# A change to a kernel

A Trainium2 kernel in raw Bass. Each change is traced through the code before it is run; then its result is given, and at the end why.

## The inputs

From the reference program:

~~~python
kernel_name = 'mk_gnn_preln_d2_gnn_r8_c8a63d'
~~~

The reference program's inputs, by name, type and shape:

~~~text
x: float32 [12500, 128]
src: int32 [400000]
dst: int32 [400000]
edge_type_8: int32 [400000]
edge_weight: float32 [400000]
L0_gnn_W1: float32 [257, 128]
L0_gnn_b1: float32 [128]
L0_gnn_W2: float32 [128, 128]
L0_gnn_b2: float32 [128]
L0_gnn_U1: float32 [256, 128]
L0_gnn_c1: float32 [128]
L0_gnn_U2: float32 [128, 128]
L0_gnn_c2: float32 [128]
L1_gnn_weight: float32 [4, 128, 128]
L1_gnn_w_comp: float32 [8, 4]
L1_gnn_root_weight: float32 [128, 128]
L1_gnn_bias: float32 [128]
~~~

## The kernel

This version passes the check below. Parts that the changes do not touch are left out, as marked.

~~~python
import concourse.bass as bass
from concourse import mybir
from contextlib import ExitStack
P = 128
GT = 4
GE = GT * P
GPI = 8
TPI = GT * GPI
PPI = GPI // 2
AHEAD = 5
HOT = 2
LOGW = 6
W = 1 << LOGW
GPL = 16
LEAD = 4
# ... lines 16 to 21 stand in the diff
def there(k):
    return not (isinstance(k, int) and k < 0)
def gnn(nc, x, dst, first, last, src_cols, dst_cols, next_cols, type_cols, w, W1, b1, W2, b2, U1, c1, U2, c2,
        basis, comp_t, root, bias, out, n_real):
    fp32, bf16, i32 = mybir.dt.float32, mybir.dt.bfloat16, mybir.dt.int32
    ALU, ACT, AX = mybir.AluOpType, mybir.ActivationFunctionType, mybir.AxisListType
    NP, D = x.shape
    NT = NP // P
    ET = src_cols.shape[1]
    EP = ET * P
    ITERS = ET // TPI
    NGRP = ITERS * GPI
    NPAIR = NGRP // 2
    NB, _, _ = basis.shape
    NR = comp_t.shape[1]
    CH = 7
    NCH = NT // CH
    CW = CH * P
    CA = 4 * P
    MP = 112
    MG = NGRP // MP
    HALF = 2 * GE
    EPS = 1e-5
    LOW = 3.0e38
    FAR = 2.0 ** 20
    assert NT % (2 * CH) == 0 and 7 * MG * GE // 2 <= NP and NGRP % MP == 0 and D == P and ITERS >= 3 and NCH >= 8
    p_tab = nc.dram_tensor("p_tab", (NP, D), fp32).ap()
    q_tab = nc.dram_tensor("q_tab", (NP + W, D), fp32).ap()
    h2_tab = nc.dram_tensor("h2_tab", (NP, D), fp32).ap()
    marks = nc.dram_tensor("marks", (2, EP), bf16).ap()
    relc_tab = nc.dram_tensor("relc_tab", (P, ET), bf16).ap()
    p_rows = p_tab.rearrange("(t p) d -> p t d", p=P)
    q_rows = q_tab[0:NP, :].rearrange("(t p) d -> p t d", p=P)
    h2_rows = h2_tab.rearrange("(t p) d -> p t d", p=P)
    x_rows = x.rearrange("(t p) d -> p t d", p=P)
    out_rows = out.rearrange("(t p) d -> p t d", p=P)
    ctx = ExitStack()
    def sem(name):
        return ctx.enter_context(nc.semaphore(name))
    def tensors(stack, tag=""):
        def sb(name, shape, dt):
            return stack.enter_context(nc.sbuf_tensor(name + tag, shape, dt))
        def ps(name, shape):
            return stack.enter_context(nc.psum_tensor(name + tag, shape, fp32))
        return sb, ps
# ... lines 67 to 72 left out
    def pairs(eng, step, lead=1):
        for i in range(lead):
            for u in range(2):
                step(i, u)
        with eng.Fori(lead, NCH // 2 - 1) as i:
# ... lines 78 to 81 left out
    def sweep(eng, step):
        for s in range(GPI):
            step(0, s)
        with eng.Fori(1, ITERS - 1) as i:
# ... lines 86 to 89 left out
    def marks_memory(work):
        n = MG * GE
        dI, pI = work[:, 0:n + 1].bitcast(i32), work[:, n:2 * n].bitcast(i32)
# ... lines 93 to 100 left out
    def marks_sync_store(sp, m, wide=False):
# ... lines 102 to 105 left out
    def marks_sync_cols(sp, m):
        dI, pI, cont, lowm, relb = m
        sp.dma_start(dI[:, 0:ET], dst_cols).then_inc(cols_loaded, 16)
        sp.dma_start(pI[:, 0:ET], next_cols).then_inc(next_loaded, 16)
    def marks_sync_end(sp, relc):
        sp.wait_ge(cols_step, 2)
        sp.dma_start(relc_tab, relc).then_inc(relc_stored, 16)
        sp.wait_ge(marks_stored, 32)
        sp.wait_ge(relc_stored, 16)
    def marks_vector(dve, m, wide=False):
# ... lines 116 to 119 left out
        base = g3(dI)[:, :, 0:1].to_broadcast([MP, MG, GE])
# ... lines 121 to 124 left out
        nc.vector.tensor_scalar(lowm, cont, -1.0, LOW, ALU.add, ALU.mult).then_inc(mark_step, 1)
        dve.wait_ge(shift_set, 1)
        nc.vector.scalar_tensor_tensor(out=g3(relb), in0=g3(dI), scalar=shift[0:MP, 0:1], in1=base,
                                       op0=ALU.add, op1=ALU.subtract).then_inc(mark_step, 1)
        if wide:
            dve.wait_ge(mark_step, 2)
            last = g3(dI)[:, :, GE - 1:GE].to_broadcast([MP, MG, GE])
            nc.vector.tensor_tensor(g3(cont), g3(dI), last, ALU.not_equal).then_inc(wide_step, 1)
            dve.wait_ge(wide_step, 1)
            nc.vector.tensor_scalar(cont, cont, FAR, W - 0.5, ALU.mult, ALU.add).then_inc(wide_step, 1)
# ... lines 135 to 137 left out
    def marks_vector_places(dve, m, base_b, relc):
        dcol, ncol = m[0][:, 0:ET], m[1][:, 0:ET]
        islast = m[2][:, 0:ET]
        g3 = lambda v: v.rearrange("p (g t) -> p g t", t=GT)
# ... lines 142 to 145 left out
        nc.vector.scalar_tensor_tensor(out=g3(relc), in0=g3(dcol), scalar=shift[:, 0:1],
                                       in1=base_b[:, :].unsqueeze(2).to_broadcast([P, NGRP, GT]),
                                       op0=ALU.add, op1=ALU.subtract).then_inc(cols_step, 1)
    def marks_vector_lasts(dve, m, relc, relL):
        dve.wait_ge(cols_step, 2)
        nc.vector.scalar_tensor_tensor(out=relL[:, :], in0=relc, scalar=1.0, in1=m[2][:, 0:ET],
                                       op0=ALU.add, op1=ALU.mult).then_inc(cols_step, 1)
        dve.wait_ge(cols_step, 3)
        nc.vector.tensor_scalar(relL[:, :], relL[:, :], -1.0, None, ALU.add).then_inc(cols_step, 1)
        dve.wait_ge(cols_step, 4)
    with ctx:
        keep, _ = tensors(ctx)
        aggT = keep("aggT", [P, NP + W], fp32)
        ident = keep("ident", [P, P], fp32)
        idx0 = keep("idx0", [P, ET], i32)
        win = keep("win", [1, NGRP], i32)
        lane = keep("lane", [P, W], fp32)
        pidx = keep("pidx", [P, 1], fp32)
        shift = keep("shift", [P, 1], fp32)
        npass = keep("npass", [1, 1], i32)
        work = aggT
# ... lines 167 to 179 left out
        hT = keep("hT", [P, NT * P], fp32)
        estack = ctx.enter_context(ExitStack())
        ekeep, _ = tensors(estack)
        relL = ekeep("relL", [P, ET], bf16)
        with ExitStack() as ph:
            sb, ps = tensors(ph)
# ... lines 186 to 196 left out
            psH = ps("psH", [P, 2, 1024])
            psP = ps("psP0", [P, 2, 1024])
# ... lines 199 to 216 left out
            with nc.Block() as block:
                @block.sync
                def _(sp):
# ... lines 220 to 225 left out
                    sp.dma_start(win[:, :], row(first)).then_inc(win_loaded, 16)
# ... lines 227 to 239 left out
                def _(pool):
# ... lines 241 to 244 left out
                    pool.iota(lane[:, :], pattern=[[1, W]], base=0, channel_multiplier=0,
# ... lines 246 to 250 left out
                def _(act):
# ... lines 252 to 255 left out
                    def norm(k):
# ... lines 257 to 259 left out
                        for t in range(CH):
                            ins = nc.scalar.activation(hn[:, k % 2, t, :], xa[:, k * CH + t, :], ACT.Relu,
                                                       bias=nmr[:, k % 2, t:t + 1], scale=rstd[:, k % 2, t:t + 1])
                        ins.then_inc(normed, 1)
                    def keep(k):
                        act.wait_ge(h_transposed, k + 1)
                        nc.scalar.activation(hT[:, k * CW:(k + 1) * CW], psH[:, k % 2, 0:CW], ACT.Copy).then_inc(h_kept, 1)
# ... lines 267 to 275 left out
                def _(pe):
                    pe.wait_ge(ident_ready, 1)
                    pe.wait_ge(w1_loaded, 16)
                    def turn(k):
# ... lines 280 to 282 left out
                        for t in range(CH):
                            ins = nc.tensor.transpose(psH[:, k % 2, t * P:(t + 1) * P], hn[:, k % 2, t, :], ident[:, :])
                        ins.then_inc(h_transposed, 1)
                    def project(k):
# ... lines 287 to 289 left out
                        for t in range(CH):
                            a = k * CW + t * P
                            ins = nc.tensor.matmul(psP[:, k % 2, t * P:(t + 1) * P], hT[:, a:a + P], w1a[:, :], start=True, stop=True)
                        ins.then_inc(p_done, 1)
# ... lines 294 to 299 left out
                def _(dve):
                    nc.vector.memset(epsc[:, :], EPS).then_inc(eps_ready, 1)
                    def moments(k):
                        dve.wait_ge(x_loaded[k], 16)
                        for t in range(CH):
                            ins = nc.vector.bn_stats(stat[:, k % 2, t, :], xa[:, k * CH + t, :])
                        ins.then_inc(stats_done, 1)
                        dve.wait_ge(stats_done, k + 1)
                        for t in range(CH):
                            ins = nc.vector.bn_aggr(mv[:, k % 2, t, :], stat[:, k % 2, t, :])
                        ins.then_inc(moments_done, 1)
                    def scale(k):
# ... lines 312 to 317 left out
                        nc.vector.scalar_tensor_tensor(out=nmr[:, k % 2, :], in0=mv[:, k % 2, :, 0], scalar=-1.0, in1=rstd[:, k % 2, :],
                                                       op0=ALU.mult, op1=ALU.mult).then_inc(scaled, 1)
# ... lines 320 to 372 left out
        def max_edges(tag, again, wide=False):
            WQ = W + wide
            with ExitStack() as ph:
                sb, ps = tensors(ph, tag)
# ... lines 377 to 380 left out
                R = sb("R", [P, 2, GE], fp32)
                O = sb("O", [P, 2, GE], fp32)
                E = sb("E", [P, 2, GT, W], fp32)
# ... lines 384 to 397 left out
                if opening:
                    w1b = sb("w1b", [P, D], fp32)
                    zrow = sb("zrow", [W, D], fp32)
                    relc = sb("relc", [P, ET], bf16)
# ... lines 402 to 406 left out
                with nc.Block() as block:
                    @block.sync
                    def _(sp):
                        if opening:
# ... lines 411 to 416 left out
                            sp.dma_start(q_tab[NP:NP + W, :], zrow[:, :]).then_inc(pad_stored, 16)
# ... lines 418 to 430 left out
                        def step(i, s):
                            k = GPI * i + s
                            if there(k - GPI):
                                sp.wait_ge(z_done, k - GPI + 1 + (s % 2 == 0))
                            sp.nop(nofuse=True)
                            r0 = sp.value_load(win[0:1, bass.ds(k, 1)], min_val=0, max_val=NP)
                            sp.dma_start(Qw[0:W, s, :], q_tab[bass.ds(r0, W), :]).then_inc(qwin_loaded[s], 16)
                            if wide:
                                r1 = sp.value_load(tail[0:1, bass.ds(k, 1)], min_val=0, max_val=NP)
                                sp.dma_start(Qw[W:WQ, s, :], q_tab[bass.ds(r1, 1), :]).then_inc(qwin_loaded[s], 16)
                            if s % 2 == 0:
                                h = s // 2
                                sp.dma_start(oh[WQ:WQ + 1, s:s + 2, :].rearrange("p a e -> p (a e)"),
                                             row(w)[:, bass.ds(k * GE, HALF)]).then_inc(wgt_loaded[h], 16)
                                if there(k - GPI):
                                    sp.wait_ge(scanned, k - GPI + 3)
                                    sp.nop(nofuse=True)
                                sp.dma_start(pl[:, h, :], marks[0, bass.ds(k * GE, HALF)].partition_broadcast(WQ)
                                             ).then_inc(places_loaded[h], 16)
                                sp.dma_start(mk[:, h, :], marks[1, bass.ds(k * GE, HALF)].partition_broadcast(P)
                                             ).then_inc(masks_loaded[h], 16)
# ... lines 452 to 458 left out
                        def step(i, s):
                            k = GPI * i + s
                            pool.wait_ge(idx_ready, k + 1)
                            pool.nop(nofuse=True)
                            if there(k - GPI):
                                pool.wait_ge(z_done, k - GPI + 1)
                                pool.nop(nofuse=True)
                            for j in range(GT):
                                pool.indirect_dma_start(G[:, s, j, :], None, p_tab,
                                                        bass.IndirectOffsetOnAxis(ap=idxs[:, s, j:j + 1], axis=0)
                                                        ).then_inc(gathered[s], 16)
                        sweep(pool, step)
                    @block.tensor
                    def _(pe):
                        if opening:
                            pe.wait_ge(w1b_loaded, 16)
                            for k in range(NCH):
                                if k >= 2:
                                    pe.wait_ge(q_copied, k - 1)
                                for t in range(CH):
                                    a = k * CW + t * P
                                    ins = nc.tensor.matmul(psQ[k % 2][:, t * P:(t + 1) * P], hT[:, a:a + P], w1b[:, :],
                                                           start=True, stop=True)
                                ins.then_inc(q_done, 1)
                        pe.wait_ge(consts_loaded, 48)
                        pe.wait_ge(w1c_loaded, 16 * GPI)
                        def z(i, s):
# ... lines 486 to 488 left out
                            pe.wait_ge(gathered[s], 16 * GT * (i + 1))
# ... lines 490 to 501 left out
                        def back(k, b):
# ... lines 503 to 505 left out
                            for j in range(GT):
                                ins = nc.tensor.transpose(psB[:, b, j * P:(j + 1) * P], R[:, b, j * P:(j + 1) * P], ident[:, :])
                            ins.then_inc(back_done, 1)
                        def pick(k, b):
# ... lines 510 to 512 left out
                            for j in range(GT):
                                ins = nc.tensor.matmul(psE[:, b, 0:W], O[:, b, j * P:(j + 1) * P], E[:, b, j, :],
                                                       start=j == 0, stop=j == GT - 1)
                            ins.then_inc(picked, 1)
                        def step(i, s):
                            k = GPI * i + s
                            z(i, s)
                            if there(k - 1):
                                msg(k - 1, (s + 1) % 2)
                            if there(k - 2):
                                back(k - 2, s % 2)
                            if there(k - 3):
                                pick(k - 3, (s + 1) % 2)
# ... lines 526 to 546 left out
                        def step(i, s):
                            k, b = GPI * i + s, s % 2
                            act.wait_ge(z_done, k + 1)
                            if there(k - 2):
                                act.wait_ge(msg_done, k - 1)
                            nc.scalar.activation(Z[:, b, :], psZ[:, b, :], ACT.Relu, bias=b1c[:, 0:1]).then_inc(relu_done, 1)
                        sweep(act, step)
                    @block.vector
                    def _(dve):
                        nc.vector.tensor_scalar(place[:, :], pidx[:, :], W - 0.5, None, ALU.min).then_inc(place_ready, 1)
                        nc.vector.memset(R[:, 1, :], 0.0).then_inc(scanned, 1)
                        def indices(i, s):
                            k = GPI * i + s
                            if there(k - GPI):
                                dve.wait_ge(gathered[s], 16 * GT * i)
                            nc.vector.tensor_copy(idxs[:, s, :], idx0[:, bass.ds(k * GT, GT)]).then_inc(idx_ready, 1)
# ... lines 563 to 569 left out
                        def scan(i, s):
# ... lines 571 to 576 left out
                            nc.vector.tensor_tensor_scan(R[:, b, :], mk[:, s // 2, b * GE:(b + 1) * GE], psM[:, b, :],
                                                         R[:, 1 - b, GE - 1:GE], ALU.add, ALU.max).then_inc(scanned, 1)
# ... lines 579 to 588 left out
                        def add(k, b):
                            dve.wait_ge(picked, k + 1)
                            after(dve, added, k)
                            dve.nop(nofuse=True)
                            r0 = dve.value_load(win[0:1, bass.ds(k, 1)], min_val=0, max_val=NP)
                            to = aggT[:, bass.ds(r0, W)]
                            nc.vector.tensor_tensor(to, psE[:, b, 0:W], to, ALU.add).then_inc(added, 1)
                        for s in range(AHEAD):
                            indices(0, s)
                        if opening:
# ... lines 599 to 603 left out
                            nc.vector.tensor_tensor(ends[:, :], ends[:, :], win[:, :], ALU.subtract).then_inc(pass_step, 1)
# ... lines 605 to 609 left out
                            nc.vector.tensor_scalar(npass[0:1, 0:1], npass[0:1, 0:1], 1.0, None, ALU.add).then_inc(pass_step, 1)
                            dve.wait_ge(pass_step, 4)
                        if not again:
                            nc.vector.memset(aggT[:, 0:NP + W], 0.0).then_inc(agg_zeroed, 1)
# ... lines 614 to 619 left out
                        def step(i, s):
                            k = GPI * i + s
                            if not (isinstance(k, int) and k + HOT >= NGRP):
                                onehot(i + (s + HOT) // GPI, (s + HOT) % GPI)
                            if not (isinstance(k, int) and k + AHEAD >= NGRP):
                                indices(i + (s + AHEAD) // GPI, (s + AHEAD) % GPI)
                            if there(k - 1):
                                scan(i - (s == 0), (s + GPI - 1) % GPI)
                            if there(k - 2):
                                picks(k - 2, s % 2)
                            if there(k - 3):
                                add(k - 3, (s + 1) % 2)
# ... lines 632 to 636 left out
                        add(NGRP - 2, 0)
                        add(NGRP - 1, 1)
        win_moved = sem("win_moved")
        def move_windows(tag, relL=None, wide=False):
            with ExitStack() as ph:
                sb, _ = tensors(ph, tag)
                if relL is None:
                    spare = hT
                    relL = sb("relLm", [P, ET], bf16)
                else:
                    spare = sb("spare", [P, 7 * MG * GE // 2], fp32)
                relc = sb("relcm", [P, ET], bf16)
                base_b = sb("basem", [P, NGRP], i32)
                m = marks_memory(spare[:, :])
                with nc.Block() as block:
                    @block.sync
                    def _(sp):
# ... lines 654 to 656 left out
                        marks_sync_end(sp, relc[:, :])
                    @block.vector
                    def _(dve):
                        step = 0 if wide else W
                        nc.vector.tensor_scalar(win[0:1, :], win[0:1, :], float(step), float(NP), ALU.add, ALU.min).then_inc(win_moved, 1)
                        nc.vector.tensor_scalar(shift[:, :], shift[:, :], -float(step), None, ALU.add).then_inc(shift_set, 1)
                        marks_vector(dve, m, wide)
                        marks_vector_places(dve, m, base_b, relc[:, :])
                        marks_vector_lasts(dve, m, relc[:, :], relL)
        def enter():
            for eng in (nc.sync, nc.gpsimd, nc.tensor, nc.scalar, nc.vector):
                eng.nop(nofuse=True)
        def passes():
            return nc.values_load(npass[0:1, 0:1], min_val=1, max_val=NP // W + 1)
        max_edges("", False)
        more = passes()
        with nc.If(more > 1):
# ... lines 674 to 677 left out
            with nc.Fori(1, more):
# ... lines 679 to 685 left out
        with ExitStack() as ph:
            sb, ps = tensors(ph)
# ... lines 688 to 703 left out
            psA = ps("psA", [P, 1024])
            psY = ps("psY", [P, 1024])
            psX = ps("psX", [P, 1024])
            psR = ps("psR", [P, 1024])
# ... lines 708 to 731 left out
            with nc.Block() as block:
                @block.sync
                def _(sp):
                    for to, frm in loads:
                        sp.dma_start(to, frm).then_inc(wts_loaded, 16)
                    sp.dma_start(xa[:, 0:2 * CH, :], x_rows[:, 0:2 * CH, :]).then_inc(x_first, 16)
                    sp.dma_start(xa[:, 2 * CH:NT, :], x_rows[:, 2 * CH:NT, :]).then_inc(x_again, 16)
                    def step(i, u):
                        k = 2 * i + u
                        sp.wait_ge(h2_rowed, k + 1)
                        sp.dma_start(h2_rows[:, bass.ds(k * CH, CH), :],
                                     hr2[:, u, :].rearrange("p (t d) -> p t d", t=CH)).then_inc(h2_stored[u], 16)
# ... lines 744 to 747 left out
                def _(pe):
                    pe.wait_ge(wts_loaded, 16 * len(loads))
                    def first_layer(k):
                        after(pe, y1_relu, k)
                        for a, n in ((0, CA), (CA, CW - CA)):
                            nc.tensor.matmul(psY[:, a:a + n], u1[:, 0, :], hT[:, bass.ds(k * CW + a, n)], start=True, stop=False)
                            ins = nc.tensor.matmul(psY[:, a:a + n], u1[:, 1, :], aggT[:, bass.ds(k * CW + a, n)], start=False, stop=True)
                        ins.then_inc(y1_done, 1)
                    def second_layer(k):
                        pe.wait_ge(y1_relu, k + 1)
                        after(pe, x1_added, k)
                        for t in range(CH):
                            ins = nc.tensor.matmul(psX[:, t * P:(t + 1) * P], y1[:, t * P:(t + 1) * P], u2[:, :],
                                                   start=True, stop=True)
                        ins.then_inc(y2_done, 1)
                    def turn(k, u):
                        pe.wait_ge(normed2, k + 1)
                        after(pe, h2_relu, k)
                        for t in range(CH):
                            ins = nc.tensor.transpose(psA[:, t * P:(t + 1) * P], hn2[:, u, t, :], ident[:, :])
                        ins.then_inc(h2_transposed, 1)
                    def root_term(k):
                        pe.wait_ge(h2_relu, k + 1)
                        after(pe, root_kept, k)
                        for a, n in ((0, CA), (CA, CW - CA)):
                            ins = nc.tensor.matmul(psR[:, a:a + n], rootw[:, :], hs2[:, a:a + n], start=True, stop=True)
                        ins.then_inc(root_done, 1)
                    def step(i, u):
                        k = 2 * i + u
                        first_layer(k)
                        if there(k - 3):
                            root_term(k - 3)
                        second_layer(k)
                        if there(k - 2):
                            turn(k - 2, u)
# ... lines 783 to 789 left out
                def _(act):
                    act.wait_ge(wts_loaded, 16 * len(loads))
                    act.wait_ge(epsd_ready, 1)
                    def update(k):
                        act.wait_ge(y1_done, k + 1)
                        after(act, y2_done, k)
                        nc.scalar.activation(y1[:, :], psY[:, 0:CW], ACT.Relu, bias=c1c[:, 0:1]).then_inc(y1_relu, 1)
                    def square(k, u):
                        act.wait_ge(centered2, k + 1)
                        after(act, xvar2_done, k)
                        nc.scalar.activation(sq2[:, :], flat(hn2[:, u, :, :]), ACT.Square).then_inc(squared2, 1)
                    def deviation(k):
                        act.wait_ge(xvar2_done, k + 1)
                        after(act, rs2_done, k)
                        nc.scalar.activation(std2[:, :], xvar2[:, :], ACT.Sqrt, bias=epsd[:, 0:1], scale=1.0 / D).then_inc(std2_done, 1)
                    def relu(k, u, n):
                        act.wait_ge(h2_transposed, k + 1)
                        after(act, root_done, k)
                        nc.scalar.activation(hs2[:, :], psA[:, 0:CW], ACT.Relu).then_inc(h2_relu, 1)
                        after(act, h2_stored[u], 16 * n)
                        nc.scalar.activation(hr2[:, u, :], flat(hn2[:, u, :, :]), ACT.Relu).then_inc(h2_rowed, 1)
                    def keep_root(k):
                        act.wait_ge(root_done, k + 1)
                        nc.scalar.activation(aggT[:, bass.ds(k * CW, CW)], psR[:, 0:CW], ACT.Identity,
                                             bias=biasc[:, 0:1]).then_inc(root_kept, 1)
                    def step(i, u):
                        k = 2 * i + u
                        update(k)
                        if there(k - 1):
                            square(k - 1, 1 - u)
                        if there(k - 3):
                            keep_root(k - 3)
                        if there(k - 1):
                            deviation(k - 1)
                        if there(k - 2):
                            relu(k - 2, u, i - 1)
# ... lines 826 to 833 left out
                @block.vector
                def _(dve):
                    nc.vector.memset(epsd[:, :], EPS).then_inc(epsd_ready, 1)
                    nc.vector.memset(aggT[:, NP:NP + W], 0.0)
                    dve.wait_ge(wts_loaded, 16 * len(loads))
                    dve.wait_ge(x_first, 16)
                    def update(k, u):
                        xc = xa[:, bass.ds(k * CH, CH), :]
                        dve.wait_ge(y2_done, k + 1)
                        nc.vector.tensor_tensor(xc, psX[:, 0:CW].rearrange("p (t d) -> p t d", t=CH), xc, ALU.add).then_inc(x1_added, 1)
                        dve.wait_ge(x1_added, k + 1)
                        nc.vector.tensor_tensor(xc, xc, c2b[:, :].unsqueeze(1).to_broadcast([P, CH, D]), ALU.add).then_inc(x1_done, 1)
                        dve.wait_ge(x1_done, k + 1)
                        dve.nop(nofuse=True)
                        nc.vector.tensor_reduce(xsum2[:, :], xc, AX.X, ALU.add).then_inc(xsum2_done, 1)
                        dve.wait_ge(xsum2_done, k + 1)
                        if there(k - 2):
                            dve.wait_ge(h2_transposed, k - 1)
                            dve.wait_ge(h2_rowed, k - 1)
                        nc.vector.scalar_tensor_tensor(out=hn2[:, u, :, :], in0=xsum2[:, :].unsqueeze(2).to_broadcast([P, CH, D]),
                                                       scalar=-1.0 / D, in1=xc, op0=ALU.mult, op1=ALU.add).then_inc(centered2, 1)
                    def scale(k, u):
                        dve.wait_ge(std2_done, k + 1)
                        nc.vector.reciprocal(rs2[:, :], std2[:, :]).then_inc(rs2_done, 1)
                        dve.wait_ge(rs2_done, k + 1)
                        nc.vector.tensor_tensor(hn2[:, u, :, :], hn2[:, u, :, :], rs2[:, :].unsqueeze(2).to_broadcast([P, CH, D]),
                                                ALU.mult).then_inc(normed2, 1)
                    def variance(k):
                        dve.wait_ge(squared2, k + 1)
                        nc.vector.tensor_reduce(xvar2[:, :], sq2[:, :].rearrange("p (t d) -> p t d", t=CH), AX.X,
                                                ALU.add).then_inc(xvar2_done, 1)
                    def step(i, u):
                        k = 2 * i + u
                        update(k, u)
                        if there(k - 1):
                            scale(k - 1, 1 - u)
                        variance(k)
                        if isinstance(k, int) and k == 1:
                            dve.wait_ge(x_again, 16)
                    pairs(dve, step)
# ... lines 874 to 879 stand in the diff
        coef_step = sem("coef_step")
        hot_ready = sem("hot_ready")
        sel_ready = sem("sel_ready")
# ... lines 883 to 908 stand in the diff
                thot = sb("thot", [P, TPI, NR], fp32)
# ... lines 910 to 927 stand in the diff
                                  allow_small_or_imprecise_dtypes=True).then_inc(l1_iota, 1)
                        def step(i, q):
                            p = PPL * i + q
                            if q % QUAD == 0:
                                pool.wait_ge(l1_idx_ready, (PPL // QUAD) * i + q // QUAD + 1)
                                pool.nop(nofuse=True)
                            if there(p - PPL):
                                pool.wait_ge(pair_done, p - PPL + 1)
                                pool.nop(nofuse=True)
                            for s in range(2 * q, 2 * q + 2):
                                for j in range(GT):
                                    pool.indirect_dma_start(G[:, s, j, :], None, h2_tab,
                                                            bass.IndirectOffsetOnAxis(ap=idxs[:, s, j:j + 1], axis=0)
                                                            ).then_inc(l1_gathered[q], 16)
# ... lines 942 to 988 stand in the diff
                            if there(p - PPL):
                                for n in range(q, q + QUAD):
                                    dve.wait_ge(l1_gathered[n], 16 * 2 * GT * i)
# ... lines 992 to 1000 stand in the diff
                            for b in range(NB):
                                ins = nc.vector.tensor_tensor(tprod[:, :, b, :], thot[:, :, :],
                                                              compb[:, b, :].unsqueeze(1).to_broadcast([P, TPI, NR]), ALU.mult)
                            ins.then_inc(coef_step, 1)
                            dve.wait_ge(coef_step, 2 * n + 1)
# ... lines 1006 to 1033 stand in the diff
                            p = PPL * i + q
# ... lines 1035 to 1048 stand in the diff
            enter()
            clear(mark_sems)
            with nc.Block() as block:
                @block.sync
                def _(sp):
                    sp.dma_start(win[:, :], row(first)).then_inc(win_reset, 16)
                @block.vector
                def _(dve):
                    dve.wait_ge(win_reset, 16)
                    nc.vector.tensor_scalar(win[0:1, :], win[0:1, :], -float(W), None, ALU.add).then_inc(win_moved, 1)
                    nc.vector.memset(shift[:, :], float(W)).then_inc(win_moved, 1)
            move_windows("_b")
        nc.end_ifs()
        sum_edges("")
        more = passes()
        with nc.If(more > 1):
            enter()
            with nc.Fori(1, more):
                clear(mark_sems + sum_sems)
                move_windows("_c")
                sum_edges("_c")
        nc.end_ifs()
        with ExitStack() as ph:
            sb, ps = tensors(ph)
            ra = sb("ra", [P, 2, CW], fp32)
            psT = ps("psT", [P, 2, 1024])
            ra_done = sem("ra_done")
            ra_transposed = sem("ra_transposed")
            x2_done = sem("x2_done")
            out_stored = sem("out_stored")
            with nc.Block() as block:
                @block.scalar
                def _(act):
                    def step(i, u):
                        k = 2 * i + u
                        if there(k - 2):
                            act.wait_ge(ra_transposed, k - 1)
                        nc.scalar.activation(ra[:, u, :], aggT[:, bass.ds(k * CW, CW)], ACT.Relu).then_inc(ra_done, 1)
                    pairs(act, step)
                @block.tensor
                def _(pe):
                    def step(i, u):
                        k = 2 * i + u
                        pe.wait_ge(ra_done, k + 1)
                        if there(k - 2):
                            pe.wait_ge(x2_done, k - 1)
                        for t in range(CH):
                            ins = nc.tensor.transpose(psT[:, u, t * P:(t + 1) * P], ra[:, u, t * P:(t + 1) * P], ident[:, :])
                        ins.then_inc(ra_transposed, 1)
                    pairs(pe, step)
                @block.vector
                def _(dve):
                    def step(i, u):
                        k = 2 * i + u
                        dve.wait_ge(ra_transposed, k + 1)
                        xc = xa[:, bass.ds(k * CH, CH), :]
                        nc.vector.tensor_tensor(xc, psT[:, u, 0:CW].rearrange("p (t d) -> p t d", t=CH), xc, ALU.add).then_inc(x2_done, 1)
                    pairs(dve, step)
                @block.sync
                def _(sp):
                    def step(i, u):
                        k = 2 * i + u
                        sp.wait_ge(x2_done, k + 1)
                        sp.dma_start(out_rows[:, bass.ds(k * CH, CH), :], xa[:, bass.ds(k * CH, CH), :]).then_inc(out_stored, 16)
                    pairs(sp, step)
                    sp.wait_ge(out_stored, 16 * NCH)
_INS = ['x', 'dst', 'first', 'last', 'src_cols', 'dst_cols', 'next_cols', 'type_cols', 'w', 'W1', 'b1', 'W2', 'b2', 'U1', 'c1',
        'U2', 'c2', 'basis', 'comp_t', 'root', 'bias']
def kernel(x, src, dst, edge_type_8, edge_weight, L0_gnn_W1, L0_gnn_b1, L0_gnn_W2, L0_gnn_b2, L0_gnn_U1, L0_gnn_c1,
# ... lines 1118 to 1125 left out
    e_pad = -(-e // (TPI * P)) * TPI * P
# ... lines 1127 to 1132 left out
    ins = {
        'x': np.pad(x, ((0, n_pad - n), (0, 0))), 'dst': np.pad(dst_pad, (1, 0), constant_values=-1),
        'first': dst_pad[::GE], 'last': dst_pad[GE - 1::GE], 'src_cols': columns(padded(src, 0)), 'dst_cols': columns(dst_pad),
        'next_cols': columns(np.pad(dst_pad, (0, 1), constant_values=-1)[1:]), 'type_cols': columns(padded(kind, 0)),
# ... lines 1137 to 1142 left out
    for name in _INS:
        a = np.ascontiguousarray(ins[name])
# ... lines 1145 to 1150 left out
~~~

## The check

Each version is built for the chip and then run in the instruction-level simulator with its race detector on. The run must end, and the outputs must be finite and agree with the reference within bounds. A version can fail by a data race, a semaphore race, a deadlock, NaN or inf, wrong values, a read of memory that it has not written, or a refusal by the build. The simulator fills memory that was never written with NaN and refuses most reads of bytes that still belong to an earlier tile.

## Change 1, to the kernel above

~~~diff
--- before.py
+++ after.py
@@ -16,6 +16,8 @@
 PPL = GPL // 2
 QUAD = 2
 BANKS = 4
+OCT = 4
+BEHIND = 11
 def after(eng, sem, n):
     if not (isinstance(n, int) and n <= 0):
         eng.wait_ge(sem, n)
@@ -874,6 +876,7 @@
                     scale(NCH - 1, 1)
         l1_consts = sem("l1_consts")
         l1_iota = sem("l1_iota")
+        kinds_loaded = [sem(f"kinds_loaded{n}") for n in range(2)]
         l1_idx_ready = sem("l1_idx_ready")
         l1_gathered = [sem(f"l1_gathered{n}") for n in range(PPL)]
         types_hot = sem("types_hot")
@@ -883,26 +886,29 @@
         pair_done = sem("pair_done")
         sums_copied = sem("sums_copied")
         l1_added = sem("l1_added")
-        sum_sems = [l1_consts, l1_iota, l1_idx_ready, *l1_gathered, types_hot, coef_step, hot_ready, sel_ready, pair_done,
+        sum_sems = [l1_consts, l1_iota, *kinds_loaded, l1_idx_ready, *l1_gathered, types_hot, coef_step, hot_ready, sel_ready, pair_done,
                     sums_copied, l1_added]
         def sum_edges(tag):
             with ExitStack() as ph:
                 sb, ps = tensors(ph, tag)
                 L1I = NGRP // GPL
                 GN, SN = GPL * GT * D, 2 * 2 * GT * NB * W
+                NOCT = NPAIR // OCT
                 assert NGRP % GPL == 0 and L1I >= 3 and GN + SN <= NT * P
                 G = hT[:, 0:GN].rearrange("p (s j d) -> p s j d", s=GPL, j=GT)
-                S = hT[:, GN:GN + SN].rearrange("p (c t b w) -> p c t b w", c=2, t=2 * GT, b=NB)
-                def rounds(eng, step):
-                    for q in range(PPL):
-                        step(0, q)
-                    with eng.Fori(1, L1I - 1) as i:
+                S = [hT[:, GN:GN + SN].rearrange("p (c t b w) -> p c t b w", c=2, t=2 * GT, b=NB),
+                     sb("S", [P, 2, 2 * GT, NB, W], fp32)]
+                def rounds(eng, step, lead=1):
+                    for i in range(lead):
+                        for q in range(PPL):
+                            step(i, q)
+                    with eng.Fori(lead, L1I - 1) as i:
                         for q in range(PPL):
                             step(i, q)
                     for q in range(PPL):
                         step(L1I - 1, q)
-                typ = sb("typ", [P, ET], i32)
-                relc = sb("relc1", [P, ET], bf16)
+                typ = sb("typ", [P, 2, TPI], i32)
+                relc = sb("relc1", [P, 2, TPI], bf16)
                 V = sb("V", [P, NB, D], fp32)
                 compb = sb("compb", [P, NB, NR], fp32)
                 rel_no = sb("rel_no", [P, NR], fp32)
@@ -910,18 +916,25 @@
                 tprod = sb("tprod", [P, TPI, NB, NR], fp32)
                 coef = sb("coef", [P, TPI, NB], fp32)
                 hot = sb("hot", [P, 2, 2 * GT, W], fp32)
-                A = sb("A", [P, 2, 2, NB, W], fp32)
+                A = sb("A", [P, 2, NB, OCT, 2 * W], fp32)
                 idxs = sb("idxs1", [P, GPL, GT], i32)
                 psA = ps("psA1", [P, BANKS, 2 * NB * W])
-                psV = ps("psV1", [P, BANKS, 512])
+                psV = ps("psV1", [P, 2, OCT * 2 * W])
                 with nc.Block() as block:
                     @block.sync
                     def _(sp):
                         sp.dma_start(V[:, :, :], basis.rearrange("b i o -> i b o")).then_inc(l1_consts, 16)
                         for b in range(NB):
                             sp.dma_start(compb[:, b, :], comp_t[b, :].partition_broadcast(P)).then_inc(l1_consts, 16)
-                        sp.dma_start(relc[:, :], relc_tab).then_inc(l1_consts, 16)
-                        sp.dma_start(typ[:, :], type_cols).then_inc(l1_consts, 16)
+                        def step(i, q):
+                            if q % OCT == 0:
+                                c, n = q // OCT, 2 * i + q // OCT
+                                if there(n - 2):
+                                    sp.wait_ge(hot_ready, OCT * (n - 2) + OCT)
+                                    sp.nop(nofuse=True)
+                                sp.dma_start(typ[:, c, :], type_cols[:, bass.ds(n * TPI, TPI)]).then_inc(kinds_loaded[c], 16)
+                                sp.dma_start(relc[:, c, :], relc_tab[:, bass.ds(n * TPI, TPI)]).then_inc(kinds_loaded[c], 16)
+                        rounds(sp, step)
                     @block.gpsimd
                     def _(pool):
                         pool.iota(rel_no[:, :], pattern=[[1, NR]], base=0, channel_multiplier=0,
@@ -942,47 +955,45 @@
                         rounds(pool, step)
                     @block.tensor
                     def _(pe):
-                        pe.wait_ge(l1_consts, 16 * (NB + 3))
+                        pe.wait_ge(l1_consts, 16 * (NB + 1))
                         def sums(i, q):
                             p, b = PPL * i + q, q % BANKS
                             if there(p - BANKS):
                                 pe.wait_ge(sums_copied, p - BANKS + 1)
+                            pe.wait_ge(sel_ready, p + 1)
                             pe.wait_ge(l1_gathered[q], 16 * 2 * GT * (i + 1))
                             for u in range(2):
-                                pe.wait_ge(sel_ready, 2 * p + u + 1)
                                 for j in range(GT):
                                     ins = nc.tensor.matmul(psA[:, b, u * NB * W:(u + 1) * NB * W], G[:, 2 * q + u, j, :],
-                                                           S[:, q % 2, u * GT + j, :, :].rearrange("p b w -> p (b w)"),
+                                                           S[q // 2 % 2][:, q % 2, u * GT + j, :, :].rearrange("p b w -> p (b w)"),
                                                            start=u + j == 0, stop=u * GT + j == 2 * GT - 1)
                             return ins
-                        def bases(p, b):
-                            pe.wait_ge(sums_copied, p + 1)
-                            if there(p - BANKS):
-                                pe.wait_ge(l1_added, 2 * (p - BANKS) + 2)
+                        def bases(c):
                             for n in range(NB):
-                                ins = nc.tensor.matmul(psV[:, b, 0:2 * W].rearrange("p (u w) -> p u w", u=2), V[:, n, :],
-                                                       A[:, b % 2, :, n, :], start=n == 0, stop=n == NB - 1)
+                                ins = nc.tensor.matmul(psV[:, c, :], V[:, n, :], A[:, c, n, :, :].rearrange("p o w -> p (o w)"),
+                                                       start=n == 0, stop=n == NB - 1)
                             return ins
                         def step(i, q):
                             p = PPL * i + q
                             ins = sums(i, q)
-                            if there(p - 2):
-                                ins = bases(p - 2, (q + BANKS - 2) % BANKS)
+                            if q % OCT == OCT - 1 and there(p - 2 * OCT + 1):
+                                ins = bases((q // OCT + 1) % 2)
                             ins.then_inc(pair_done, 1)
                         rounds(pe, step)
-                        bases(NPAIR - 2, BANKS - 2).then_inc(pair_done, 1)
-                        bases(NPAIR - 1, BANKS - 1).then_inc(pair_done, 1)
+                        pe.wait_ge(sums_copied, NPAIR)
+                        bases((NOCT - 1) % 2).then_inc(pair_done, 1)
                     @block.scalar
                     def _(act):
                         def step(i, q):
                             p = PPL * i + q
                             act.wait_ge(pair_done, p + 1)
-                            nc.scalar.activation(A[:, q % 2, :, :, :].rearrange("p u b w -> p (u b w)"), psA[:, q % BANKS, :],
+                            nc.scalar.activation(A[:, q // OCT, :, q % OCT, :].rearrange("p b (u w) -> p b u w", u=2),
+                                                 psA[:, q % BANKS, :].rearrange("p (u b w) -> p b u w", u=2, b=NB),
                                                  ACT.Copy).then_inc(sums_copied, 1)
                         rounds(act, step)
                     @block.vector
                     def _(dve):
-                        dve.wait_ge(l1_consts, 16 * (NB + 3))
+                        dve.wait_ge(l1_consts, 16 * (NB + 1))
                         dve.wait_ge(l1_iota, 1)
                         def indices(i, q):
                             p = PPL * i + q
@@ -992,9 +1003,10 @@
                             dve.nop(nofuse=True)
                             nc.vector.tensor_copy(idxs[:, 2 * q:2 * (q + QUAD), :].rearrange("p s j -> p (s j)"),
                                                   idx0[:, bass.ds(p * 2 * GT, QUAD * 2 * GT)]).then_inc(l1_idx_ready, 1)
-                        def coefs(n):
-                            dve.nop(nofuse=True)
-                            nc.vector.tensor_tensor(thot[:, :, :], typ[:, bass.ds(n * TPI, TPI)].unsqueeze(2).to_broadcast([P, TPI, NR]),
+                        def coefs(i, c):
+                            n = 2 * i + c
+                            dve.wait_ge(kinds_loaded[c], 32 * (i + 1))
+                            nc.vector.tensor_tensor(thot[:, :, :], typ[:, c, :].unsqueeze(2).to_broadcast([P, TPI, NR]),
                                                     rel_no[:, :].unsqueeze(1).to_broadcast([P, TPI, NR]),
                                                     ALU.is_equal).then_inc(types_hot, 1)
                             dve.wait_ge(types_hot, n + 1)
@@ -1006,28 +1018,31 @@
                             nc.vector.tensor_reduce(coef[:, :, :], tprod[:, :, :, :], AX.X, ALU.add).then_inc(coef_step, 1)
                         def select(i, q):
                             p = PPL * i + q
+                            c, t = q // PPI, q % PPI * 2 * GT
                             if there(p - 2):
-                                dve.wait_ge(pair_done, p - 1)
+                                dve.wait_ge(sel_ready, p - 1)
                             nc.vector.tensor_tensor(hot[:, q % 2, :, :], lane[:, :].unsqueeze(1).to_broadcast([P, 2 * GT, W]),
-                                                    relc[:, bass.ds(p * 2 * GT, 2 * GT)].unsqueeze(2).to_broadcast([P, 2 * GT, W]),
+                                                    relc[:, c, t:t + 2 * GT].unsqueeze(2).to_broadcast([P, 2 * GT, W]),
                                                     ALU.is_equal).then_inc(hot_ready, 1)
                             dve.wait_ge(hot_ready, p + 1)
-                            dve.wait_ge(coef_step, 2 * (2 * i + q // PPI) + 2)
+                            dve.wait_ge(coef_step, 2 * (2 * i + c) + 2)
+                            if there(p - 4):
+                                dve.wait_ge(pair_done, p - 3)
                             for u in range(2):
-                                t, c = u * GT, (q % PPI * 2 + u) * GT
-                                nc.vector.tensor_tensor(S[:, q % 2, t:t + GT, :, :],
-                                                        hot[:, q % 2, t:t + GT, :].unsqueeze(2).to_broadcast([P, GT, NB, W]),
-                                                        coef[:, c:c + GT, :].unsqueeze(3).to_broadcast([P, GT, NB, W]),
-                                                        ALU.mult).then_inc(sel_ready, 1)
-                        def add(p, b):
-                            dve.wait_ge(pair_done, p + 3)
-                            for u in range(2):
-                                k = 2 * p + u
-                                after(dve, l1_added, k)
-                                dve.nop(nofuse=True)
-                                r0 = dve.value_load(win[0:1, bass.ds(k, 1)], min_val=0, max_val=NP)
-                                to = aggT[:, bass.ds(r0, W)]
-                                nc.vector.tensor_tensor(to, psV[:, b, u * W:(u + 1) * W], to, ALU.add).then_inc(l1_added, 1)
+                                a = u * GT
+                                ins = nc.vector.tensor_tensor(S[q // 2 % 2][:, q % 2, a:a + GT, :, :],
+                                                              hot[:, q % 2, a:a + GT, :].unsqueeze(2).to_broadcast([P, GT, NB, W]),
+                                                              coef[:, t + a:t + a + GT, :].unsqueeze(3).to_broadcast([P, GT, NB, W]),
+                                                              ALU.mult)
+                            ins.then_inc(sel_ready, 1)
+                        def add(k, o, g):
+                            dve.wait_ge(pair_done, OCT * (o + 2))
+                            after(dve, l1_added, k)
+                            dve.nop(nofuse=True)
+                            r0 = dve.value_load(win[0:1, bass.ds(k, 1)], min_val=0, max_val=NP)
+                            to = aggT[:, bass.ds(r0, W)]
+                            c = (o if isinstance(o, int) else g // 8) % 2
+                            nc.vector.tensor_tensor(to, psV[:, c, g % 8 * W:(g % 8 + 1) * W], to, ALU.add).then_inc(l1_added, 1)
                         for q in range(0, LEAD, QUAD):
                             indices(0, q)
                         def step(i, q):
@@ -1035,14 +1050,17 @@
                             if q % QUAD == 0 and not (isinstance(p, int) and p + LEAD >= NPAIR):
                                 indices(i + (q + LEAD) // PPL, (q + LEAD) % PPL)
                             if q % PPI == 0:
-                                coefs(2 * i + q // PPI)
+                                coefs(i, q // PPI)
                             select(i, q)
-                            if there(p - 3):
-                                add(p - 3, (q + BANKS - 3) % BANKS)
-                        rounds(dve, step)
-                        add(NPAIR - 3, BANKS - 3)
-                        add(NPAIR - 2, BANKS - 2)
-                        add(NPAIR - 1, BANKS - 1)
+                            if there(p - BEHIND):
+                                g = 2 * (q - BEHIND) + 2 * GPL
+                                for u in range(2):
+                                    add(2 * (p - BEHIND) + u, 2 * i + (g + u) // 8 - 4, g + u)
+                        rounds(dve, step, 2)
+                        for k in range(2 * (NPAIR - BEHIND), NGRP):
+                            if k // 8 == NOCT - 1:
+                                dve.wait_ge(pair_done, NPAIR + 1)
+                            add(k, min(k // 8, NOCT - 2), k)
         win_reset = sem("win_reset")
         more = passes()
         with nc.If(more > 1):
~~~

### Trace

1. Hunks in order.
 - Constants `OCT = 4` and `BEHIND = 11` are added.
 - Semaphores `kinds_loaded[0..1]` are added and joined to `sum_sems`.
 - `S` becomes two tensors, the old `hT` part and a new SBUF one. `rounds` takes `lead`. `typ` and `relc` shrink to `[P, 2, TPI]`.
 - `A` becomes `[P, 2, NB, OCT, 2W]`. `psV` becomes two slots of 512 fp32.
 - sync: streams `typ` and `relc`.
 - tensor: waits on `l1_consts`, one `sel_ready` per pair, and `bases` once per octet.
 - scalar: new layout of the copy into `A`.
 - vector: `coefs(i, c)`, `select` waits, `add(k, o, g)`.
 - vector tail: `rounds(dve, step, 2)` and a tail loop over `k`.

2. Constants. PPL = 8, PPI = 4, GT = 4, TPI = 32, W = 64. One pair is 2 groups and one octet is 4 pairs, or 8 groups. NPAIR = 8·L1I and NOCT = 2·L1I, which is even. psA slots hold 2·NB·64 fp32; with NB = 4 that is 512, one bank each, so 4 + 2 = 6 banks of 8. Each `bases` output is 4·2·64 = 512 fp32, exactly one bank, which is legal.

3. Streaming. Octet n = 2i + c loads columns 32n to 32n+31, and NOCT·32 = ET. Reuse waits for `hot_ready` ≥ 4(n-2)+4, so all four `hot` reads of octet n-2 are complete. The `typ` read of n-2 came before them and was waited for through `types_hot`. The vector engine waits `kinds_loaded[c]` ≥ 32(i+1). Two DMAs of 16 make 32, and the next two on that semaphore are issued only after this wait has passed, so no increments mix. `relc_tab` was stored under `sp.wait_ge(relc_stored, 16)`. `l1_consts` now receives 1 + NB DMAs, matching `16 * (NB + 1)`. Closed.

4. `select` and S. Slot = (q//2%2, q%2), so p = 0..3 use four distinct slots and p = 4 returns to the first. The write waits `pair_done` ≥ p-3, which marks the sums of pair p-4 finished. For `hot`, pair p overwrites the slot read by p-2, behind `sel_ready` ≥ p-1. Only the u = 1 multiply increments; the Trainium skill's VectorE page says an op starts after the previous pipe empties, and the queue is strict FIFO, so u = 0 has landed too. Indices: t = (q%4)·8 reaches 24, and t+8 = 32 fits `relc` and `coef`. Closed.

5. `A` copy. psA is ordered (u b w), and the output `A[:, q//4, :, q%4, :]` is viewed as b u w on both sides, so values match. `bases` for octet o runs at p = 4o+7: p = 7 gives c = (1+1)%2 = 0 for octet 0, and p = 11 (q = 3) gives c = 1 for octet 1. Is the copied data ready, with the `sums_copied` wait gone from `bases`? `sums` at p = 7 waits `sums_copied` ≥ 4, which covers pairs 0..3. In general 4o+4 is waited for. Overwrite of `A[c]` by octet o+2 starts at p = 4o+8 and waits `pair_done` ≥ 4o+9, beyond the 4o+8 that the last bases matmul supplies. Closed.

6. psV reuse, with the `l1_added` wait removed. `bases` of octet o overwrites octet o-2. It follows `sums(4o+7)`, which waits `sel_ready` ≥ 4o+8. Before `select(4o+7)` the vector stream has done step 4o+6, whose adds reach k = 2(4o+6-11)+1 = 8o-9. The last group of octet o-2 is 8(o-2)+7 = 8o-9. The bound is exact and the vector queue is in order, so the overwrite is ordered.

7. Adds in the rounds. First add: i = 1, q = 3, p = 11, g = 2(3-11)+32 = 16, k = 0, o = 2+2-4 = 0. It waits `pair_done` ≥ 8, the increment on octet 0's bases. Middle: i = 2, q = 0, p = 16, g = 10, k = 10, o = 4+1-4 = 1, symbolic. The column slot is 10%8 = 2 and c = 10//8%2 = 1, correct for octet 1. It waits ≥ 12, reached with pair 11, already selected; no deadlock. Lead 2 makes p = 8..10 integers, so their adds are skipped rightly.

8. Tail. The last step covers k up to 2(NPAIR-12)+1, and the loop takes k from NGRP-22 to NGRP-1. For k//8 = NOCT-1 the wait `pair_done` ≥ NPAIR+1 is supplied by `bases((NOCT - 1) % 2).then_inc(pair_done, 1)`, after `sums_copied` = NPAIR. That `bases` writes slot (NOCT-1)%2 = 1. Which slot does the add read? The call is `add(k, min(k // 8, NOCT - 2), k)`, so o = NOCT-2, an integer. Then `c = (o if isinstance(o, int) else g // 8) % 2` takes o, giving (NOCT-2)%2 = 0. The `g // 8` branch, which would give 1, is not used. So the last 8 groups read psV slot 0, holding octet NOCT-2.

9. Consequence. Groups NGRP-8 to NGRP-1 add the sums of groups NGRP-16 to NGRP-9 into their own windows, and their own sums in slot 1 are never read. The values are finite, written, and ordered by the waits. Are these groups mere padding? `e_pad = -(-e // (TPI * P)) * TPI * P` rounds to 4096 edges, exactly 8 groups, so for any e > 0 the last octet holds at least one real edge. Even with few real edges, its windows receive a foreign octet's nonzero sums. `aggT` then passes through ReLU into the output rows of the last nodes.

10. Gathers. `G` reuse waits `pair_done` ≥ p-7, still after the sums of p-8; `indices` runs LEAD = 4 pairs ahead, one more than any wait in `select` needs. The gather side holds.

11. Space. S adds 16384 B and A adds 12288 B. The streamed `typ` and `relc` return 6·ET - 384 B. Some tensors (among lines 679 to 703) are not printed, so no total is formed here; a refusal remains possible but unshown.

12. Weighing. Synchronisation of the new octet scheme closes everywhere, with exact margins in steps 5 and 6. The slot choice in the tail is wrong on every schedule. Provided the build accepts the memory, the run should end with finite output that disagrees with the reference in the nodes of the last windows.

Verdict before the run: it gives wrong values (chance of passing: 4 in 100).

### Result

The version failed with a data race.

~~~text
PsumBankConflict: PSUM bank conflict (core 0): PE WRITE(psV1) and the earlier DVE READ(psV1) both use PSUM bank 5, partitions 0-31, and nothing orders them: the earlier instruction is DVE instruction #7785 and engine PE is only synchronized with DVE instructions through #7777.
Prior Instruction I-12928 : DVE TensorTensor out=[dt.float32@aggT_set:R[DVE_tmp_12931][[12608, 128], [1, 64]]] in=[dt.float32@psV1_set+960:[[1024, 128], [1, 64]], dt.float32@aggT_set:R[DVE_tmp_12931][[12608, 128], [1, 64]]] op=AluOpType.add  update:S[l1_added]++1
Current Instruction I-11476 :  PE Matmult wait:S[sums_copied]>=392 out=[dt.float32@psV1_set+512:[[1024, 128], [1, 512]]] in=[dt.float32@A_set+2048:[[4096, 128], [1, 512]], dt.float32@V_set:[[512, 128], [1, 128]]] start_tensor_calc=True stop_tensor_calc=False tile_size=(128, 128) tile_position=(0, 0) 
~~~

## Trying a fix

The current instruction waits for `sums_copied` ≥ 392, so NPAIR = 392, NGRP = 784, NOCT = 98. It is the last `bases`, writing octet 97 at `psV1_set+512`, slot 1. The earlier add reads +960, column 448: group 767, the last of octet 95. `bases` moved to octets by the change and lost its `l1_added` wait. In the rounds `sel_ready` orders the reuse; the last `bases` has no later pair. After select(391) (#7777) come groups 760 to 767, #7778 to #7785. PE must wait for 8·(NOCT-2) = 768 adds; those need `pair_done` ≤ 388, so placing the wait there makes no cycle. Separately, as step 8 shows, `o` = 96 selects slot 0 for octet 97. `g` equals k modulo 16 at every call, so `g // 8 % 2` selects correctly.

~~~diff
--- before.py
+++ after.py
@@ -982,4 +982,5 @@
                         rounds(pe, step)
                         pe.wait_ge(sums_copied, NPAIR)
+                        pe.wait_ge(l1_added, 8 * (NOCT - 2))
                         bases((NOCT - 1) % 2).then_inc(pair_done, 1)
                     @block.scalar
@@ -1042,5 +1043,5 @@
                             r0 = dve.value_load(win[0:1, bass.ds(k, 1)], min_val=0, max_val=NP)
                             to = aggT[:, bass.ds(r0, W)]
-                            c = (o if isinstance(o, int) else g // 8) % 2
+                            c = g // 8 % 2
                             nc.vector.tensor_tensor(to, psV[:, c, g % 8 * W:(g % 8 + 1) * W], to, ALU.add).then_inc(l1_added, 1)
                         for q in range(0, LEAD, QUAD):
~~~

The new wait puts all reads of octet 95 before slot 1 is overwritten. Vector can reach 768 adds without the final `bases`, so no deadlock arises; later increments follow the counted ones on the same queue. The slot formula gives octet 97 slot 1 and leaves the rounds unchanged. No memory is added. The run had already reached the end of one sum phase, so the remaining risk lies in repeated passes and the closing phase. Chance of passing: 91 in 100.

The patched version passed the check.

The patched version passed the simulator's check; it was not run on a chip. The wait asks for just the adds that free slot 1, so it cures the race and gives up no safe overlap and no part of the change. Wait and slot formula were tested together, so the pass proves neither hunk alone; the slot's need rests on the code. The result does not say whether the repeated pass ran.

## Why change 1 failed

The rule that decides is on the Trainium skill's PSUM page: a TensorE write and a VectorE read of one bank and quadrant must be kept apart. Before the change, `pe.wait_ge(l1_added, 2 * (p - BANKS) + 2)` protected the slot. A chip is exposed too: the page describes `PSUM_COLLISION` and wrong data, and an early overwrite would spoil the sums. Not run.

The trace in hindsight. Step 6 went wrong. It called psV reuse ordered because `bases` of octet o "follows `sums(4o+7)`", assuming this for every octet. It holds up to octet 96, at pair 391. The `bases` of octet 97 follows pair 391 as well, which for it is only 4o+3. The step's own bound was not redone for that call, though the printed tail shows it.

Step 8 quoted that tail `bases` and checked its inputs, its increment and its slot, but not the earlier reads of that slot, so the claim in step 12 that synchronisation "closes everywhere" is false.

The wrong slot of step 8 is sound by the code: groups 776 to 783 take o = 96 and read slot 0. The patched version lacks this fault, since `c = g // 8 % 2` gives 1. Its numerical effect was not run; the race was reported first.

Step 4 leans on the VectorE page's drain to say that the u = 0 multiply has landed. The same page says that the drain is not a data-visibility fence, so that argument is weak. The patched version keeps the single increment, and the message does not concern it.

The remark in step 10 that `LEAD` is "one more than any wait in `select` needs" compares unrelated things and supports nothing.

To carry over. When a change drops a buffer-reuse wait and relies on the loop's lag for ordering, redo the bound for each call after the loop, where the usual later iterations that supply the ordering no longer exist.
